# Retiming of the attention pipeline: placement of the row-max turns, the attend stage and the unit finish in the per-engine queues

A Trainium2 kernel in raw Bass, reviewed for correctness before it was run.

## The reference

~~~python
import numpy as np
import jax
import jax.numpy as jnp
def _softmax(x, axis=-1):
    return jax.nn.softmax(x, axis=axis)
def _gelu(x):
    return jax.nn.gelu(x, approximate=True)
def _silu(x):
    return jax.nn.silu(x)
def _sigmoid(x):
    return jax.nn.sigmoid(x)
def _layernorm(x, axis=-1, eps=1e-05):
    m = jnp.mean(x, axis=axis, keepdims=True)
    v = jnp.var(x, axis=axis, keepdims=True)
    return (x - m) / jnp.sqrt(v + eps)
def _scatter_add(tgt, idx, src, axis=0):
    return tgt.at[idx].add(src)
def _segment_sum(src, seg, n):
    return jax.ops.segment_sum(src, seg, n)
kernel_name = 'mk_xattn_ffn_d1_seqx_r4_3b9cda'
def setup_inputs(seed: int=0):
    np.random.seed(seed)
    _w = jnp.asarray
    def _rec_inputs():
        import jax
        import jax.numpy as jnp
        _rk = jax.random.key(seed)
        x = -0.0002928 + 1 * jax.random.normal(jax.random.fold_in(_rk, 1), (8, 256, 512), jnp.float32)
        _lenS = 256 - jax.random.randint(jax.random.fold_in(_rk, 7), (8,), 0, max(1, 256 // 4) + 1, jnp.int32)
        _lenS2 = 256 - jax.random.randint(jax.random.fold_in(_rk, 8), (8,), 0, max(1, 256 // 4) + 1, jnp.int32)
        _ctx_2048P = jax.random.normal(jax.random.fold_in(_rk, 11), (8, 16, 512), jnp.float32)
        _ctx_2048c = jax.random.dirichlet(jax.random.fold_in(_rk, 511), 0.3 * jnp.ones((16,), jnp.float32), (8, 256))
        _ctx_2048t = jnp.einsum('bsk,bkd->bsd', _ctx_2048c, _ctx_2048P)
        _ctx_2048t = _ctx_2048t * jax.lax.rsqrt(jnp.mean(jnp.square(_ctx_2048t)) + 1e-12) * 0.953939
        ctx_2048 = -1.39393e-06 + 0.999914 * (_ctx_2048t + 0.3 * jax.random.normal(jax.random.fold_in(_rk, 611), (8, 256, 512), jnp.float32))
        _validS = jnp.arange(256)[None, :] < _lenS[:, None]
        _validS2 = jnp.arange(256)[None, :] < _lenS2[:, None]
        _causal = jnp.tril(jnp.ones((256, 256), dtype=bool))
        mask_Bx1x2048_fk1 = jnp.where(jnp.ones((8, 1, 512), dtype=bool), 1.0, 0.0).astype(jnp.float32)
        return (x, ctx_2048, mask_Bx1x2048_fk1)
    x, ctx_2048, mask_Bx1x2048_fk1 = _rec_inputs()
    def _L0_xattn_setup():
        import math
        import jax, jax.numpy as jnp
        import numpy as np
        SIZE = 256
        HEADS = 16
        HEAD_DIM = SIZE // HEADS
        B, T, S = (2, 512, 512)
        NEG = 1000000.0
        key = jax.random.key(seed)
        ks = jax.random.split(key, 10)
        target = jax.random.normal(ks[0], (B, SIZE, T), dtype=jnp.float32)
        source = jax.random.normal(ks[1], (B, SIZE, S), dtype=jnp.float32)
        target_mask = (jax.random.uniform(ks[2], (B, 1, T)) > 0.1).astype(jnp.float32)
        source_mask = (jax.random.uniform(ks[3], (B, 1, S)) > 0.1).astype(jnp.float32)
        scale = 1.0 / math.sqrt(SIZE)
        Wq = jax.random.normal(ks[4], (SIZE, SIZE), dtype=jnp.float32) * scale
        Wk = jax.random.normal(ks[5], (SIZE, SIZE), dtype=jnp.float32) * scale
        Wv = jax.random.normal(ks[6], (SIZE, SIZE), dtype=jnp.float32) * scale
        bq = jax.random.normal(ks[7], (SIZE,), dtype=jnp.float32) * 0.01
        bk = jax.random.normal(ks[8], (SIZE,), dtype=jnp.float32) * 0.01
        bv = jax.random.normal(ks[9], (SIZE,), dtype=jnp.float32) * 0.01
        return {'target': target, 'source': source, 'target_mask': target_mask, 'source_mask': source_mask, 'Wq': Wq, 'bq': bq, 'Wk': Wk, 'bk': bk, 'Wv': Wv, 'bv': bv}
    _L0_xattn_all = _L0_xattn_setup()
    _L0_xattn_in = {k: v for k, v in _L0_xattn_all.items() if k in ('Wq', 'bq', 'Wk', 'bk', 'Wv', 'bv')}
    del _L0_xattn_all
    def _L0_ffn_setup():
        import jax, jax.numpy as jnp
        import numpy as np
        B, S, H, I, E, NS, TOPK = (2, 256, 512, 352, 8, 1, 2)
        SCALE = 1.0
        key = jax.random.key(seed)
        ks = jax.random.split(key, 8)
        init = lambda k, shp: jax.random.normal(k, shp, dtype=jnp.float32) * 0.02
        return dict(x=jax.random.normal(ks[0], (B, S, H), dtype=jnp.float32), router_w=init(ks[1], (E, H)), shared_gate=init(ks[2], (I, H)), shared_up=init(ks[3], (I, H)), shared_down=init(ks[4], (H, I)), w_gate=init(ks[5], (E, I, H)), w_up=init(ks[6], (E, I, H)), w_down=init(ks[7], (E, H, I)))
    _L0_ffn_all = _L0_ffn_setup()
    _L0_ffn_in = {k: v for k, v in _L0_ffn_all.items() if k in ('router_w', 'shared_gate', 'shared_up', 'shared_down', 'w_gate', 'w_up', 'w_down')}
    del _L0_ffn_all
    return {'x': x, 'ctx_2048': ctx_2048, 'mask_Bx1x2048_fk1': mask_Bx1x2048_fk1, 'L0_xattn_Wq': _L0_xattn_in['Wq'], 'L0_xattn_bq': _L0_xattn_in['bq'], 'L0_xattn_Wk': _L0_xattn_in['Wk'], 'L0_xattn_bk': _L0_xattn_in['bk'], 'L0_xattn_Wv': _L0_xattn_in['Wv'], 'L0_xattn_bv': _L0_xattn_in['bv'], 'L0_ffn_router_w': _L0_ffn_in['router_w'], 'L0_ffn_shared_gate': _L0_ffn_in['shared_gate'], 'L0_ffn_shared_up': _L0_ffn_in['shared_up'], 'L0_ffn_shared_down': _L0_ffn_in['shared_down'], 'L0_ffn_w_gate': _L0_ffn_in['w_gate'], 'L0_ffn_w_up': _L0_ffn_in['w_up'], 'L0_ffn_w_down': _L0_ffn_in['w_down']}
def reference(x, ctx_2048, mask_Bx1x2048_fk1, L0_xattn_Wq, L0_xattn_bq, L0_xattn_Wk, L0_xattn_bk, L0_xattn_Wv, L0_xattn_bv, L0_ffn_router_w, L0_ffn_shared_gate, L0_ffn_shared_up, L0_ffn_shared_down, L0_ffn_w_gate, L0_ffn_w_up, L0_ffn_w_down):
    import jax
    import jax.numpy as jnp
    def _L0_xattn_ref(target, source, target_mask, source_mask, Wq, bq, Wk, bk, Wv, bv):
        import math
        import jax, jax.numpy as jnp
        import numpy as np
        SIZE = 256
        HEADS = 16
        HEAD_DIM = SIZE // HEADS
        B, T, S = (2, 512, 512)
        NEG = 1000000.0
        b, _, t = target.shape
        s = source.shape[-1]
        q = jnp.einsum('oc,bct->bot', Wq, target) + bq[None, :, None]
        k = jnp.einsum('oc,bcs->bos', Wk, source) + bk[None, :, None]
        v = jnp.einsum('oc,bcs->bos', Wv, source) + bv[None, :, None]
        q = q.reshape(b, HEADS, HEAD_DIM, t)
        k = k.reshape(b, HEADS, HEAD_DIM, s)
        v = v.reshape(b, HEADS, HEAD_DIM, s)
        dot = jnp.einsum('bhdt,bhds->bhts', q, k) / math.sqrt(HEAD_DIM)
        mask = target_mask[:, :, :, None] * source_mask[:, :, None, :]
        dot = mask * dot - (1.0 - mask) * NEG
        amap = jax.nn.softmax(dot, axis=-1) * mask
        out = jnp.einsum('bhts,bhds->bhdt', amap, v)
        return out.reshape(b, HEADS * HEAD_DIM, t)
    def _L0_ffn_ref(x, router_w, shared_gate, shared_up, shared_down, w_gate, w_up, w_down):
        import jax, jax.numpy as jnp
        import numpy as np
        B, S, H, I, E, NS, TOPK = (2, 256, 512, 352, 8, 1, 2)
        SCALE = 1.0
        Bs, Ss, Hs = x.shape
        flat = x.reshape(-1, Hs)
        N = flat.shape[0]
        g = flat @ shared_gate.T
        u = flat @ shared_up.T
        shared_out = jax.nn.sigmoid(g) * u @ shared_down.T
        logits = flat @ router_w.T
        weights = jax.nn.softmax(logits, axis=-1)
        top_w, top_idx = jax.lax.top_k(weights, TOPK)
        top_w = top_w * SCALE
        comb = jnp.zeros_like(weights).at[jnp.arange(N)[:, None], top_idx].add(top_w)
        xb = flat.astype(jnp.bfloat16)
        wg = w_gate.astype(jnp.bfloat16)
        wu = w_up.astype(jnp.bfloat16)
        wd = w_down.astype(jnp.bfloat16)
        ge = jnp.einsum('nh,eih->nei', xb, wg)
        ue = jnp.einsum('nh,eih->nei', xb, wu)
        he = jax.nn.sigmoid(ge) * ue
        de = jnp.einsum('nei,ehi->neh', he, wd)
        routed = (comb.astype(jnp.bfloat16)[:, :, None] * de).astype(jnp.float32).sum(axis=1)
        return x + shared_out.reshape(Bs, Ss, Hs) + routed.reshape(Bs, Ss, Hs)
    x = x + _L0_xattn_ref(_layernorm(x, axis=-1), ctx_2048, mask_Bx1x2048_fk1, mask_Bx1x2048_fk1, L0_xattn_Wq, L0_xattn_bq, L0_xattn_Wk, L0_xattn_bk, L0_xattn_Wv, L0_xattn_bv)
    x = x + _L0_ffn_ref(_layernorm(x, axis=-1), L0_ffn_router_w, L0_ffn_shared_gate, L0_ffn_shared_up, L0_ffn_shared_down, L0_ffn_w_gate, L0_ffn_w_up, L0_ffn_w_down)
    return x
_drawn_inputs = setup_inputs
def setup_inputs(seed=0):
    import zlib
    import numpy as np
    out = dict(_drawn_inputs(seed))
    spreads = {}
    factors = {'L0_xattn_bv': 7.111,
     'L0_ffn_router_w': 6.552,
     'L0_ffn_shared_gate': 24.332,
     'L0_ffn_w_gate': 8.0,
     'L0_ffn_w_up': 5.625,
     'L0_ffn_w_down': 5.622}
    for name, (base, spread) in spreads.items():
        noise = np.random.default_rng([zlib.crc32(name.encode()), seed]).standard_normal(out[name].shape)
        drawn = base * np.exp(spread * noise) if base else spread * noise
        out[name] = jnp.asarray(drawn.astype(out[name].dtype))
    for name, factor in factors.items():
        out[name] = (out[name] * factor).astype(out[name].dtype)
    return out
~~~

## The kernel before

This version passed the check below.

Parts that the change does not touch are left out, as marked.

~~~python
import concourse.bass as bass
from concourse import mybir
from contextlib import ExitStack
F32 = mybir.dt.float32
BF = mybir.dt.bfloat16
U32 = mybir.dt.uint32
I32 = mybir.dt.int32
ALU = mybir.AluOpType
ACT = mybir.ActivationFunctionType
AX = mybir.AxisListType
B = 8
T = 512
NU = 16
NG = 32
NE = 8
NTILE = 39
NP = 20
NPRE = 3
NX = 105
NK = 108
QP = (0, 0, 1, 1, 0, 2)
KP = (0, 1, 0, 1, 2, 0)
SP = (0, .4, 2.0, 2.8)
STP = (.8, 1.2, 1.6, 2.4)
AVP = 3.2
IW = (128, 128, 96)
class Queue:
    def __init__(self):
        self.items = []
    def at(self, when, emit):
        self.items.append((when, len(self.items), emit))
    def run(self, eng):
        for _, _, emit in sorted(self.items, key=lambda x: x[:2]):
# ... lines 34 to 41 left out
def xattn_moe(nc, x, ctx, mask, maskc, wqkv, bqk, bv, sg, su, sd, we, out):
    prt = nc.dram_tensor("scr_parts", (NU, 2, 128, 3, T), BF, kind="Internal").ap()
    auxq = nc.dram_tensor("scr_auxq", (B, 9, T), BF, kind="Internal").ap()
    auxk = nc.dram_tensor("scr_auxk", (B, 12, T), BF, kind="Internal").ap()
    sums = nc.dram_tensor("scr_sums", (NU, 8, T), F32, kind="Internal").ap()
    recs = nc.dram_tensor("scr_recs", (NU, 128, 32), F32, kind="Internal").ap()
    xs = nc.dram_tensor("scr_xs", (256 * NP, T), BF, kind="Internal").ap()
    ys = nc.dram_tensor("scr_ys", (128 * NTILE, T), BF, kind="Internal").ap()
    stack = ExitStack()
    with stack:
        def sb(name, shape, dt):
            return stack.enter_context(nc.sbuf_tensor(name, shape, dt))
        def sem(name):
            return stack.enter_context(nc.semaphore(name))
        X = sb("X", [128, 16, T], F32)
        ident = sb("ident", [128, 128], F32)
        identb = sb("identb", [128, 128], BF)
        SW = sb("SW", [128, 4384], F32)
        sgw = SW[:, 0:1440].rearrange("p (k i) -> p k i", k=4)
        suw = SW[:, 1440:2848].rearrange("p (k i) -> p k i", k=4)
        sdw = SW[:, 2848:4384].rearrange("p (k i) -> p k i", k=3)
        YB0 = sb("YB0", [128, 8, T], BF)
        BIG = sb("BIG", [128, 8, 4352], BF)
        big = BIG[:, :, :].rearrange("p e n -> p (e n)")
        QK = big[:, 0:24576].rearrange("p (a b c d) -> p a b c d", a=3, b=2, c=8)
        late = big[:, 24576:34816].bitcast(F32)
        VT = late[:, 0:4096].rearrange("p (a b c d) -> p a b c d", a=2, b=4, c=16)
        FB = late[:, 4096:5120].rearrange("p (a t) -> p a t", a=2)
        E = sb("E", [128, 4, 4, T], F32)
        CT = sb("CT", [128, 2, 2, T], F32)
        XN = sb("XN", [128, 2, 2, T], F32)
        WP = sb("WP", [128, 3072], F32)
        WQ = WP[:, 0:1536].rearrange("p (a b c) -> p a b c", a=3, b=2)
        PT = WP[:, 1536:3072].bitcast(BF).rearrange("p (a b c) -> p a b c", a=2, b=3)
        ML = sb("ML", [128, 2, 4, T], F32)
        MB, U, A = ML[:, 0, 0:2, :], ML[:, 0, 2:4, :], ML[:, 1, 0:2, :]
        RB, T1 = ML[:, 1, 2, :], ML[:, 1, 3, :]
        bvB = sb("bvB", [128, 256], F32)
        bqkc = sb("bqkc", [128, 4], F32)
        smc = sb("smc", [128, 32], F32)
        TM = sb("TM", [128, B, 32], F32)
        zero = sb("zero", [128, 1], F32)
        mhalf = sb("mhalf", [128, 4], F32)
        MX = sb("MX", [128, 2, 16], F32)
        NR = sb("NR", [128, 16], F32)
        NMP = sb("NMP", [128, 2, 4, 12], BF)
        NT = sb("NT", [12, T], BF)
        SM = sb("SM", [128, 32], F32)
        RC = sb("RC", [128, 32], F32)
        ST6 = sb("ST6", [128, 4, 6], F32)
        MV = sb("MV", [128, 4, 2], F32)
        VE = sb("VE", [128, 4], F32)
        R0 = sb("R0", [128, 4], F32)
        RT = sb("RT", [128, 4], F32)
        RR = sb("RR", [128, 2, 4], F32)
        NMR = sb("NMR", [128, 2, 4], F32)
        iotai = sb("iotai", [128, NTILE], I32)
        iotaf = sb("iotaf", [128, NTILE], F32)
        rev8 = sb("rev8", [128, 8], F32)
        M8 = sb("M8", [128, 16, 2], F32)
        SL = sb("SL", [128, 2, 16], U32)
        ET = sb("ET", [128, NTILE], I32)
        PS = stack.enter_context(nc.psum_tensor("PS", [128, 8, T], F32))
        AVB, MIS = 6, 7
        misb = PS[0:12, MIS, :].bitcast(BF)
        qkf = QK[:, :, :, :, :].rearrange("p a b c d -> p (a b c d)")
        ef = E[:, :, :, :].rearrange("p a b c -> p (a b c)")
        MK = ef[:, 1536:1568]
        Z = ef[:, 1568:1664].rearrange("p (k t) -> p k t", k=3)
        ZP = ef[:, 1664:1808].bitcast(BF).rearrange("p (r k t) -> p r k t", r=3, k=3)
        yT = [E[:, b, :, :] for b in range(4)]
        TH = WP[:, 2048:3072].rearrange("p (a n) -> p a n", a=2)
        Y = [CT[:, :, :, :].rearrange("p a b n -> p (a b) n"), XN[:, :, :, :].rearrange("p a b n -> p (a b) n")]
        YBF = [YB0[:, 0:4, :], YB0[:, 4:8, :]] + [ML[:, 0, 2 * i:2 * i + 2, :].rearrange("p a t -> p (a t)").bitcast(BF)
                                                  .rearrange("p (a t) -> p a t", a=4) for i in range(2)]
        HS = WP[:, 0:2048].rearrange("p (r a n) -> p r a n", r=2, a=2)
        HS2 = ML[:, 1, :, :]
        H2 = (3, 0, 1, 2)
        at = [2944]
        def table(shape, dt=F32, rows=128):
            n = 1
            for k in shape:
                n *= k
            v = late[0:rows, at[0]:at[0] + n]
            at[0] += n
            if dt is not F32:
                v = v.bitcast(dt)
            return v if len(shape) == 1 else v.rearrange("p (a b) -> p a b", a=shape[0])
        LG = table([T], rows=8)
        LT, LE = table([4, 8]), table([4, 8])
        LM, LS = table([4]), table([4])
        EQ = table([4, 8])
        OH = [table([16, 8]), table([16, 8])]
        MM, PF, TT, S0, S1, PO = (table([16, 8]) for _ in range(6))
        CM = late[:, at[0] - 512:at[0] - 512 + 8 * NTILE].rearrange("p (a b) -> p a b", b=8)
        NI = table([8], I32)
        TC, I0, I1, BX = (table([8]) for _ in range(4))
        SF = table([16])
        EF = table([NTILE])
        tri, ones = table([128]), table([128])
        rv = rev8[:, :].rearrange("p (o a) -> p o a", o=1).broadcast_to([128, 4, 8])
        cf = CT[:, :, :, :].rearrange("p a b n -> p (a b n)").bitcast(BF)
        xf = XN[:, :, :, :].rearrange("p a b n -> p (a b n)").bitcast(BF)
        XS = [cf[:, 1024 * i:1024 * i + 1024].rearrange("p (a n) -> p a n", a=2) for i in range(2)]
        XT = [cf[:, 2048 + 1024 * i:3072 + 1024 * i].rearrange("p (k n) -> p k n", k=4) for i in range(2)]
        YS = [xf[:, 1024 * i:1024 * i + 1024].rearrange("p (a n) -> p a n", a=2) for i in range(2)]
        HT = [xf[:, 2048 + 768 * i:2816 + 768 * i].rearrange("p (k n) -> p k n", k=3) for i in range(2)]
        HE = E[:, 2, 0, 0:384].bitcast(BF).rearrange("p (a n) -> p a n", a=2)
        GB = E[:, 0, 0:4, :].rearrange("p a t -> p (a t)").bitcast(BF).rearrange("p (a t) -> p a t", a=8)
        def qb(u):
            return (u % 3 - 1) % 3
        s = {n: sem(n) for n in (
            "we", "fill", "fz", "tr", "M", "rt", "sc", "yb", "xt", "xte", "g2", "th2", "h2", "d2", "de2", "ga", "hp", "ht", "hte",
            "w1", "w2", "tm", "fr0", "fr1", "pt0", "pt1",
            "w", "sw", "msk", "ax", "axw", "id", "vt1", "cst", "S", "mx", "nm", "nmt", "nmc", "ST", "ex", "av",
            "ave", "mm", "me", "qk", "vv", "vs", "fr", "pt", "sr", "rc", "rw", "rb", "a", "lnA", "lnP", "lnB", "xn",
            "dch", "pch", "ach", "gu", "te", "th", "h", "lg", "dn", "de", "ba", "y", "le", "rx", "out", "c1")}
        s_x = [sem(f"x{i}") for i in range(B)]
        s_ct = [sem(f"ct{i}") for i in range(2)]
        s_mb = [sem(f"mb{i}") for i in range(2)]
        s_pw = [sem(f"pw{i}") for i in range(2)]
        s_ld = [sem(f"ld{i}") for i in range(3)]
        s_nl = [sem(f"nl{i}") for i in range(2)]
        s_u = [sem(f"u{i}") for i in range(2)]
        s_ys = [sem(f"ys{i}") for i in range(2)]
        s_xs = [sem(f"xs{i}") for i in range(2)]
        s_g = [sem(f"gth{i}") for i in range(8)]
        pe, act, dve, pool, sp = (Queue() for _ in range(5))
        dch, pch = Chain(s["dch"]), Chain(s["pch"])
        uses = []
        for w in range(NU):
            uses += [(w - 3 + 8.6 / 32, ("q", w)), (w - 3 + 16.6 / 32, ("k", w)), (w - 2 + 28.6 / 32, ("v", w))]
        for g in range(NG):
            uses.append(((g // 2 - 1 + 24.5 / 32) if g % 2 == 0 else (g // 2 + 4.5 / 32), ("n", g)))
        uses.sort()
        mi = {name: i for i, (_, name) in enumerate(uses)}
        mt = {name: t for t, name in uses}
        def load_x(b):
            return lambda e: e.dma_start(X[:, 2 * b:2 * b + 2, :], x[b].rearrange("(o p) t -> p o t", p=128))\
                .then_inc(s_x[b], 16)
        def load_source(e, b):
            e.dma_start(CT[:, b % 2, :, :], ctx[b].rearrange("(o p) t -> p o t", p=128)).then_inc(s_ct[b % 2], 16)
        def load_mask(e, b):
            e.dma_start(MB[:, b % 2, :], mask[b:b + 1, :].broadcast_to([128, T])).then_inc(s_mb[b % 2], 16)
        def load_one(e):
            load_x(1)(e)
            load_source(e, 1)
            load_mask(e, 1)
        def sp_setup(e):
            e.dma_start(MK[:, :], mask.rearrange("b (c t) -> (b c) t", t=32)).then_inc(s["msk"], 16)
            load_x(0)(e)
            e.dma_start(WQ[:, 0, :, :], wqkv[:, 0]).then_inc(s["w"], 16)
            e.dma_start(bqkc[:, :], bqk).then_inc(s["w"], 16)
            load_source(e, 0)
            e.dma_start(WQ[:, 1, :, :], wqkv[:, 1]).then_inc(s["w1"], 16)
            load_mask(e, 0)
            load_one(e)
            e.wait_ge(s["ax"], 1)
            for r, (p, k) in enumerate([(0, 0), (1, 0), (2, 0)] + [(p, 1) for p in QP]):
                e.dma_start(auxq[:, r, :].rearrange("b (c t) -> b c t", t=32), ZP[:, p, k, :]).then_inc(s["axw"], 16)
            for r, p in enumerate(KP):
                e.dma_start(auxk[:, 3 + r, :].rearrange("b (c t) -> b c t", t=32), ZP[:, p, 2, :])\
                    .then_inc(s["axw"], 16)
            e.dma_start(auxk[:, 0:3, :].rearrange("b r t -> b (r t)"), ef[0:8, 0:768].bitcast(BF))\
                .then_inc(s["axw"], 16)
            e.dma_start(auxk[:, 9:12, :].rearrange("b r t -> b (r t)"), ef[0:8, 768:1536].bitcast(BF))\
                .then_inc(s["axw"], 16)
            e.dma_start(WQ[:, 2, :, :], wqkv[:, 2]).then_inc(s["w2"], 16)
            e.dma_start(bvB[:, :], bv.broadcast_to([128, 256])).then_inc(s["cst"], 16)
            e.dma_start(smc[:, :], maskc).then_inc(s["cst"], 16)
        def fill_slots(i):
            def f(e):
                if i == 0:
                    e.wait_ge(s["fz"], 1)
                e.dma_start(xs[256 * i:256 * i + 256].rearrange("(a p) t -> p a t", p=128), YB0[:, 0:2, :])\
                    .then_inc(s["fill"], 16)
            return f
        for i in range(NP):
            sp.at(3.27 + .5 * i, fill_slots(i))
        def load_tm(e):
            m8 = mask.rearrange("b (c t) -> b c t", t=32)
            for b in range(B):
                e.dma_start(TM[:, b, :], m8[b:b + 1].broadcast_to([8, 16, 32])).then_inc(s["tm"], 16)
        sp.at(0.01, load_tm)
        for b in range(2, B):
            sp.at(2 * b - 6 + .02, load_x(b))
        def load_shared(e):
            e.dma_start(SW[:, 0:1440], sg).then_inc(s["sw"], 16)
            e.dma_start(SW[:, 1440:2848], su).then_inc(s["sw"], 16)
            e.dma_start(SW[:, 2848:4384], sd).then_inc(s["sw"], 16)
        sp.at(10.02, load_shared)
        sp.at(-20, sp_setup)
        def load_expert(i):
            def emit(e):
                e.dma_start(BIG[:, i, :], we[i]).then_inc(s["we"], 16)
            return emit
        def pool_setup(e):
            e.memset(mhalf[:, :], -0.5)
            e.memset(zero[:, :], 0.0)
            e.memset(YB0[:, 0:2, :], 0.0).then_inc(s["fz"], 1)
            e.memset(ident[:, :], 0.0).then_inc(s["id"], 1)
            e.wait_ge(s["id"], 1)
            e.affine_select(out=ident[:, :], in_=ident[:, :], compare_op=ALU.not_equal, fill=1.0, base=0,
                            pattern=[[-1, 128]], channel_multiplier=1).then_inc(s["id"], 1)
            e.memset(identb[:, :], 0.0).then_inc(s["id"], 1)
            e.wait_ge(s["id"], 3)
            e.affine_select(out=identb[:, :], in_=identb[:, :], compare_op=ALU.not_equal, fill=1.0, base=0,
                            pattern=[[-1, 128]], channel_multiplier=1).then_inc(s["id"], 1)
            e.iota(iotai[:, :], [[1, NTILE]], base=0, channel_multiplier=0).then_inc(s["id"], 1)
            e.wait_ge(s["id"], 5)
            e.tensor_copy(iotaf[:, :], iotai[:, :]).then_inc(s["id"], 1)
            e.wait_ge(s["id"], 6)
            e.tensor_scalar(rev8[:, :], iotaf[:, 0:8], -1.0, 8.0, ALU.mult, ALU.add).then_inc(s["id"], 1)
        pool.at(-20, pool_setup)
        def dve_setup(e):
            e.memset(VT[:, :, :, :, :], 1.0).then_inc(s["vt1"], 1)
        dve.at(-10.5, dve_setup)
        def dve_aux(e):
            e.memset(ef[0:8, 0:768].bitcast(BF), -1000.0)
            e.memset(ef[0:8, 768:1536].bitcast(BF), 1.0)
            e.wait_ge(s["msk"], 16)
            e.tensor_scalar(Z[:, 0, :], MK[:, :], -1.0, -1000.0, ALU.add, ALU.mult)
            e.tensor_scalar(Z[:, 1, :], MK[:, :], 1.0, None, ALU.mult)
            dch.step(e, e.tensor_scalar(Z[:, 2, :], MK[:, :], -1.0, 1000000.0, ALU.add, ALU.mult))
            dch.step(e, e.tensor_copy(ZP[:, 0, :, :], Z[:, :, :]))
            dch.step(e, e.tensor_tensor(Z[:, :, :], Z[:, :, :], ZP[:, 0, :, :], ALU.subtract))
            dch.step(e, e.tensor_copy(ZP[:, 1, :, :], Z[:, :, :]))
            e.tensor_tensor(ZP[:, 2, :, :], Z[:, :, :], ZP[:, 1, :, :], ALU.subtract).then_inc(s["ax"], 1)
        dve.at(-15, dve_aux)
        def norm(n, tA, tP, tB, tN):
            k = 2 if n < 8 else 4
            x0 = 2 * n if n < 8 else 4 * (n - 8)
            def stage_a(e):
                if n < 8:
                    e.wait_ge(s_x[n], 16)
                else:
                    e.wait_ge(s["a"], 4 * (n - 7))
                if n:
                    e.wait_ge(s["lnB"], n)
                for i in range(k):
                    dch.step(e, e.bn_stats(ST6[:, i, :], X[:, x0 + i, :]))
                for i in range(k):
                    ins = e.bn_aggr(MV[:, i, :], ST6[:, i, :])
                dch.step(e, ins)
                e.tensor_scalar(VE[:, 0:k], MV[:, 0:k, 1], 1e-5, None, ALU.add).then_inc(s["lnA"], 1)
            def stage_p(e):
                e.wait_ge(s["lnA"], n + 1)
                if n:
                    e.wait_ge(s["lnB"], n)
                e.tensor_tensor(R0[:, 0:k], VE[:, 0:k], mhalf[:, 0:k], ALU.pow).then_inc(s["lnP"], 1)
            def stage_b(e):
# ... lines 293 to 398 left out
                    dst = QK[:, qb(w), i, :, :]
                    src = prt[w, i].rearrange("(h d) r t -> r d h t", d=16)
                    for j in range(6):
                        e.dma_start(dst[16 * j:16 * j + 16], src[parts[j]]).then_inc(done, 16)
                e.dma_start(QK[96:105, qb(w), 0, :, :],
                            auxq[b].rearrange("r (o t) -> r o t", o=1).broadcast_to([9, 8, T])).then_inc(done, 16)
                e.dma_start(QK[96:108, qb(w), 1, :, :],
                            auxk[b].rearrange("r (o t) -> r o t", o=1).broadcast_to([12, 8, T])).then_inc(done, 16)
            sp.at(w - 2 + 1 / 32, emit)
        def project_v(w):
            b, half = w // 2, w % 2
            name = ("v", w)
            t0 = mt[name]
            def mm(j):
                def emit(e):
                    if j == 0:
                        e.wait_ge(s["me"], mi[name])
                        e.wait_ge(s_ct[b % 2], 16 * (b // 2 + 1))
                        if w == 0:
                            e.wait_ge(s["w2"], 16)
                    st = 2 * half + j
                    for kt in range(2):
                        ins = e.matmul(PS[:, MIS, 256 * j:256 * j + 256], CT[:, b % 2, kt, 128 * st:128 * st + 128],
                                       WQ[:, 2, kt, :], start=(kt == 0), stop=(kt == 1))
                    if j == 1:
                        ins.then_inc(s["mm"], 1)
                return emit
            pe.at(t0, mm(0))
            pe.at(t0 + 4 / 32, mm(1))
            def evac(e):
                e.wait_ge(s["mm"], mi[name] + 1)
                if w == 0:
                    e.wait_ge(s["cst"], 32)
                    e.wait_ge(s["vt1"], 1)
                if b >= 2:
                    e.wait_ge(s["av"], 16 * (b - 1))
                for j in range(2):
                    ins = e.tensor_tensor(VT[:, b % 2, 2 * half + j, :, 0:16],
                                          PS[:, MIS, 256 * j:256 * j + 256].rearrange("p (h d) -> p h d", d=16),
                                          bvB[:, :].rearrange("p (h d) -> p h d", d=16), ALU.add)
                    if j == 0:
                        ins.then_inc(s["vv"], 1)
                ins.then_inc(s["me"], 1)
            dve.at(t0 + 5.2 / 32, evac)
            def scale(e):
                e.wait_ge(s["vv"], w + 1)
                e.wait_ge(s["me"], mi[name] + 1)
                for j in range(2):
                    st = 2 * half + j
                    v = VT[:, b % 2, st, :, 0:16]
                    m = smc[:, 4 * b + st:4 * b + st + 1].rearrange("p (a c) -> p a c", a=1).broadcast_to([128, 16, 16])
                    ins = e.tensor_tensor(v, v, m, ALU.mult)
                    ins.then_inc(s["vs"], 1)
            pool.at(t0 + 5.5 / 32, scale)
        def load_ctx(b):
            def emit(e):
                e.wait_ge(s["mm"], mi["v", 2 * b - 3] + 1)
                load_source(e, b)
                e.wait_ge(s["fr0"], 2 * b - 2)
                e.wait_ge(s["fr1"], 2 * b - 2)
                load_mask(e, b)
            sp.at(mt["v", 2 * b - 3] + 4 / 32, emit)
        def scores_max(g):
            u, h0 = g // 2, 4 * (g % 2)
            t0 = g / 2 - 1
            for n in range(16):
                hh, tt = n // 4, n % 4
                N = 16 * g + n
                def mm(e, hh=hh, tt=tt, n=n, N=N):
                    if n == 0 and g % 2 == 0:
                        e.wait_ge(s_ld[u % 3], 14 * 16 * (u // 3 + 1))
                    if N >= 2:
                        e.wait_ge(s["mx"], N - 1)
                    e.matmul(PS[:, N % 2, :], QK[0:NX, qb(u), 0, h0 + hh, 128 * tt:128 * tt + 128],
                             QK[0:NX, qb(u), 1, h0 + hh, :], start=True, stop=True).then_inc(s["S"], 1)
                def mx(e, hh=hh, tt=tt, n=n, N=N):
                    e.wait_ge(s["S"], N + 1)
                    e.tensor_reduce(MX[:, g % 2, 4 * tt + hh:4 * tt + hh + 1], PS[:, N % 2, :], AX.X, ALU.max)\
                        .then_inc(s["mx"], 1)
                pe.at(t0 + (n - n % 4 + SP[n % 4]) / 32, mm)
                dve.at(t0 + (n + .9) / 32, mx)
            def split(e):
                e.wait_ge(s["mx"], 16 * (g + 1))
                if g:
                    e.wait_ge(s["nm"], g)
                else:
                    e.wait_ge(s["ax"], 1)
                if g >= 2:
                    e.wait_ge(s["mm"], mi["n", g - 2] + 1)
                p = NMP[:, g % 2, :, :]
                r = NR[:, :].rearrange("p (t h) -> p t h", t=4)
                dch.step(e, e.tensor_scalar(NR[:, :], MX[:, g % 2, :], -1.0, None, ALU.mult))
                dch.step(e, e.tensor_copy(p[:, :, 0:4], r))
                dch.step(e, e.tensor_tensor(r, r, p[:, :, 0:4], ALU.subtract))
                dch.step(e, e.tensor_copy(p[:, :, 4:8], r))
                e.tensor_tensor(p[:, :, 8:12], r, p[:, :, 4:8], ALU.subtract).then_inc(s["nm"], 1)
            dve.at(t0 + 16.5 / 32, split)
            def turn(e):
                e.wait_ge(s["me"], mi["n", g])
                e.wait_ge(s["nm"], g + 1)
                if g == 0:
                    e.wait_ge(s["id"], 4)
                for tt in range(4):
                    ins = e.transpose(misb[:, 128 * tt:128 * tt + 128], NMP[:, g % 2, tt, :], identb[:, :])
                ins.then_inc(s["mm"], 1)
            pe.at(mt["n", g], turn)
            def evac(e):
                e.wait_ge(s["mm"], mi["n", g] + 1)
                if g:
                    e.wait_ge(s_nl[(g - 1) % 2], 16 * ((g - 1) // 2 + 1))
                e.activation(NT[:, :], misb[:, 0:T], ACT.Copy).then_inc(s["me"], 1)
                e.wait_ge(s["me"], mi["n", g] + 1)
                e.wait_ge(s_ld[u % 3], 14 * 16 * (u // 3 + 1))
                e.dma_start(QK[NX:NK, qb(u), 0, h0:h0 + 4, :], NT[:, :]).then_inc(s_nl[g % 2], 16)
            act.at(mt["n", g] + 1.2 / 32, evac)
        def attend(g):
            u, h0, b = g // 2, 4 * (g % 2), g // 4
            t0 = g / 2
            for st in range(4):
                for hh in range(4):
                    k = 16 * g + 4 * st + hh
                    xi = k // 2
                    def mm(e, st=st, hh=hh, k=k, xi=xi):
                        if st == 0 and hh == 0:
                            e.wait_ge(s_nl[g % 2], 16 * (g // 2 + 1))
                        if k % 2 == 0 and xi >= 2:
                            e.wait_ge(s["ex"], xi - 1)
                        ins = e.matmul(PS[:, 2 + 2 * (xi % 2) + k % 2, :],
                                       QK[0:NK, qb(u), 1, h0 + hh, 128 * st:128 * st + 128],
                                       QK[0:NK, qb(u), 0, h0 + hh, :], start=True, stop=True)
                        if k % 2 == 1:
                            ins.then_inc(s["ST"], 1)
                    pe.at(t0 + (4 * st + STP[hh]) / 32, mm)
                for j in range(2):
                    xi = 8 * g + 2 * st + j
                    def ex(e, st=st, j=j, xi=xi):
                        e.wait_ge(s["ST"], xi + 1)
                        if 4 * g + st >= 4:
                            e.wait_ge(s["av"], 4 * g + st - 3)
                        elif xi == 0:
                            e.wait_ge(s["axw"], 17 * 16)
                        bank = 2 + 2 * (xi % 2)
                        e.activation(E[:, st, 2 * j:2 * j + 2, :], PS[:, bank:bank + 2, :], ACT.Exp)\
                            .then_inc(s["ex"], 1)
                    act.at(t0 + (4 * st + 2 * j + 2) / 32, ex)
                def av(e, st=st):
                    e.wait_ge(s["ex"], 2 * (4 * g + st) + 2)
                    if st == 0:
                        if g:
                            e.wait_ge(s["ave"], g)
                        if g % 4 == 0:
                            e.wait_ge(s["vs"], 4 * (b + 1))
                    for hh in range(4):
                        ins = e.matmul(PS[32 * hh:32 * hh + 32, AVB, :],
                                       VT[:, b % 2, st, 4 * (g % 4) + hh, :], E[:, st, hh, :],
                                       start=(st == 0), stop=(st == 3))
                    ins.then_inc(s["av"], 1)
                pe.at(t0 + (4 * st + 4 + AVP) / 32, av)
            def evac(e):
                e.wait_ge(s["av"], 4 * g + 4)
                if g >= 2:
                    e.wait_ge(s_u[g % 2], 80 * (g // 2))
                e.activation(U[:, g % 2, :], PS[:, AVB, :], ACT.Copy).then_inc(s["ave"], 1)
            act.at(t0 + 20.2 / 32, evac)
            def move(e):
                e.wait_ge(s["ave"], g + 1)
                if g % 2 == 0 and u >= 2:
                    e.wait_ge(s["a"], u - 1)
                if u == 0 and g == 0:
                    e.wait_ge(s["ax"], 1)
                for hh in range(4):
                    r = 64 * (g % 2) + 16 * hh
                    e.dma_start(A[r:r + 16, u % 2, :], U[32 * hh:32 * hh + 16, g % 2, :]).then_inc(s_u[g % 2], 16)
                e.dma_start(sums[u, h0:h0 + 4], U[16:128:32, g % 2, :]).then_inc(s_u[g % 2], 16)
            sp.at(t0 + 21.5 / 32, move)
        def finish_unit(u):
            b, o = u // 2, u % 2
            t0 = u + 1 + 6 / 32
            def read(e):
                e.wait_ge(s_u[0], 80 * (u + 1))
                e.wait_ge(s_u[1], 80 * (u + 1))
                if u:
                    e.wait_ge(s["rc"], u)
                e.dma_start(SM[:, :], sums[u].rearrange("h (c t) -> (h c) t", t=32)).then_inc(s["sr"], 16)
            sp.at(t0 + 3 / 32, read)
            def recip(e):
                e.wait_ge(s["sr"], 16 * (u + 1))
                if u:
                    e.wait_ge(s["rw"], 16 * u)
                if u == 0:
                    e.wait_ge(s["tm"], 16 * B)
                dch.step(e, e.reciprocal(RC[:, :], SM[:, :]))
                e.tensor_tensor(RC[:, :], RC[:, :], TM[:, b, :], ALU.mult).then_inc(s["rc"], 1)
            dve.at(t0 + 14.9 / 32, recip)
            def spread(e):
                e.wait_ge(s["rc"], u + 1)
                e.dma_start(recs[u], RC[:, :]).then_inc(s["rw"], 16)
                e.wait_ge(s["rw"], 16 * (u + 1))
                if u:
                    e.wait_ge(s["a"], u)
                e.dma_start(RB[:, :], recs[u].rearrange("(h o c) t -> h o (c t)", o=1, c=16)
                            .broadcast_to([8, 16, T])).then_inc(s["rb"], 16)
            sp.at(t0 + 16.5 / 32, spread)
            def add(e):
                e.wait_ge(s["rb"], 16 * (u + 1))
                e.wait_ge(s_u[0], 80 * (u + 1))
                e.wait_ge(s_u[1], 80 * (u + 1))
                e.wait_ge(s["xn"], b + 1)
                pch.step(e, e.tensor_tensor(RB[:, :], A[:, u % 2, :], RB[:, :], ALU.mult))
                e.tensor_tensor(X[:, u, :], X[:, u, :], RB[:, :], ALU.add).then_inc(s["a"], 1)
            pool.at(t0 + 24 / 32, add)
        norm(0, -12, -12, -11, -11)
        norm(1, -1.5, -1.45, -1.4, -1.35)
        for b in range(2, B):
            norm(b, 2 * b - 5 + .70, 2 * b - 5 + .75, 2 * b - 4 + .31, 2 * b - 4 + .40)
        for w in range(NU):
            project_qk(w, 0)
            project_qk(w, 1)
            project_v(w)
            load_unit(w)
        for b in range(2, B):
            load_ctx(b)
        for g in range(NG):
            scores_max(g)
            attend(g)
        for u in range(NU):
            finish_unit(u)
        seq = [("T", 0, 0), ("T", 0, 1), ("T", 1, 0), ("G", 0, 2), ("T", 1, 1), ("G", 0, 0), ("T", 2, 0), ("R", 0),
               ("G", 1, 2), ("T", 2, 1), ("T", 3, 0), ("R", 1), ("T", 3, 1), ("G", 2, 2), ("R", 2), ("G", 3, 2), ("R", 3),
               ("G", 0, 1), ("C",), ("G", 1, 0), ("G", 1, 1)]
        seq += [("D", 0, nt) for nt in range(NPRE)] + [("G", 2, 0), ("G", 2, 1), ("G", 3, 0), ("G", 3, 1)]
        last = [("D", blk, nt) for blk in range(4) for nt in range(4)][NPRE:]
        guq = [q for q in seq if q[0] in "TG"]
        gi = {q: i for i, q in enumerate(guq)}
        tq = {q: i for i, q in enumerate([q for q in guq if q[0] == "T"])}
        hq = {q: i for i, q in enumerate([q for q in guq if q[0] == "G"])}
        dq = {q: i for i, q in enumerate([q for q in seq + last if q[0] in "RDC"])}
        ndq = len(dq) - len(last)
        tuse = {blk: gi["T", blk, 1] for blk in range(4)}
        base, dt_ = 17.0, 1 / 32
        tb = base + len(seq) * dt_ + 1
        def when(item):
            if item in last:
                return tb + NP + 2.1 + last.index(item) * 2.5
            if item in (("R", 3), ("C",)):
                return base + (seq.index(item) + 1.2) * dt_
            return base + seq.index(item) * dt_
        def wait_pair(e, q):
            i = gi[q] - 2
            if i >= 0:
                p = guq[i]
                if p[0] == "T":
                    e.wait_ge(s["te"], tq[p] + 1)
                else:
                    e.wait_ge(s["h"], hq[p] + 1)
        def bc(ap, n=4):
            return ap.rearrange("p (a o) -> p a o", o=1).broadcast_to([128, n, 8])
        def turn_block(blk, j):
            item = ("T", blk, j)
            pair = 2 * (gi[item] % 2)
            def mm(e):
                if blk == 0 and j == 0:
                    e.wait_ge(s["mx"], 16 * NG)
                    e.wait_ge(s["ex"], 8 * NG)
                    e.wait_ge(s["ave"], NG)
                    e.wait_ge(s["me"], len(uses))
                wait_pair(e, item)
                e.wait_ge(s["xn"], 8 + blk + 1)
                for k in (2 * j, 2 * j + 1):
                    for nt in range(4):
                        ins = e.transpose(PS[:, pair + k % 2, 128 * nt:128 * nt + 128],
                                          Y[blk % 2][:, nt, 128 * k:128 * k + 128], ident[:, :])
                ins.then_inc(s["gu"], 1)
            pe.at(when(item), mm)
            def evac(e):
                e.wait_ge(s["gu"], gi[item] + 1)
                if blk == 0 and j == 0:
                    e.wait_ge(s["av"], 4 * NG)
                e.activation(yT[blk][:, 2 * j:2 * j + 2, :], PS[:, pair:pair + 2, :], ACT.Copy).then_inc(s["te"], 1)
            act.at(when(item) + .5 * dt_, evac)
        def shared_gate_up(blk, it):
            item = ("G", blk, it)
            pair = 2 * (gi[item] % 2)
            w = IW[it]
            def mm(c, k):
                def f(e):
                    if c == 0 and k == 0:
                        wait_pair(e, item)
                        e.wait_ge(s["te"], 2 * (blk + 1))
                        if blk == 0:
                            e.wait_ge(s["sw"], 48)
                    wide = w + 8 if it == 2 and c == 0 else w
                    ins = e.matmul(PS[0:wide, pair + c, :], (sgw, suw)[c][:, k, 128 * it:128 * it + wide],
                                   yT[blk][:, k, :], start=(k == 0), stop=(k == 3))
                    if c == 1 and k == 3:
# ... lines 694 to 713 left out
            def hidden(e):
# ... lines 715 to 723 left out
                else:
# ... lines 725 to 727 left out
                    else:
                        e.wait_ge(s["mm"], len(uses))
                        e.wait_ge(s_pw[0], 16 * NU)
                        dst = HS[0:w, blk, it, :]
# ... lines 732 to 1109 left out
def kernel(**inputs):
# ... lines 1111 to 1139 left out
    args = {n: nc.dram_tensor(f"in_{n}", v.shape, mybir.dt.from_np(v.dtype), kind="ExternalInput").ap()
            for n, v in arrays.items()}
    out = nc.dram_tensor("out_0", (8, 256, 512), F32, kind="ExternalOutput").ap()
# ... lines 1143 to 1146 left out
~~~

## The change

The kernel sorts each engine's instructions by a nominal time, so the numbers passed to `at` decide the program order. This version moves the transposes of the negated row maxima earlier, to just after the shared PSUM bank `MIS` should be free. It then starts `attend` and `finish_unit` four slots (4/32 of a unit) sooner. The aim is to shorten the latency from scores to residual add while leaving the arithmetic, buffers and semaphore counts unchanged.

~~~diff
--- before.py
+++ after.py
@@ -171,9 +171,9 @@
         uses = []
         for w in range(NU):
             uses += [(w - 3 + 8.6 / 32, ("q", w)), (w - 3 + 16.6 / 32, ("k", w)), (w - 2 + 28.6 / 32, ("v", w))]
         for g in range(NG):
-            uses.append(((g // 2 - 1 + 24.5 / 32) if g % 2 == 0 else (g // 2 + 4.5 / 32), ("n", g)))
+            uses.append(((g // 2 - 1 + 22 / 32) if g % 2 == 0 else (g // 2 + 2.5 / 32), ("n", g)))
         uses.sort()
         mi = {name: i for i, (_, name) in enumerate(uses)}
         mt = {name: t for t, name in uses}
         def load_x(b):
@@ -512,9 +512,9 @@
                 e.dma_start(QK[NX:NK, qb(u), 0, h0:h0 + 4, :], NT[:, :]).then_inc(s_nl[g % 2], 16)
             act.at(mt["n", g] + 1.2 / 32, evac)
         def attend(g):
             u, h0, b = g // 2, 4 * (g % 2), g // 4
-            t0 = g / 2
+            t0 = g / 2 - 4 / 32
             for st in range(4):
                 for hh in range(4):
                     k = 16 * g + 4 * st + hh
                     xi = k // 2
@@ -572,9 +572,9 @@
                 e.dma_start(sums[u, h0:h0 + 4], U[16:128:32, g % 2, :]).then_inc(s_u[g % 2], 16)
             sp.at(t0 + 21.5 / 32, move)
         def finish_unit(u):
             b, o = u // 2, u % 2
-            t0 = u + 1 + 6 / 32
+            t0 = u + 1 + 2 / 32
             def read(e):
                 e.wait_ge(s_u[0], 80 * (u + 1))
                 e.wait_ge(s_u[1], 80 * (u + 1))
                 if u:
~~~

## The check

The check is the build for the chip, then a run in the instruction-level simulator with its race detector on. The run must end, and the outputs must be finite and agree with the reference within bounds. The ways it can end:

A. it passes
B. a data race: two accesses to the same memory (SBUF, PSUM or DRAM) that nothing orders, a PSUM bank conflict among them
C. a semaphore race: a wait that different increments can meet, or an increment or clear that is not ordered with a wait and can change what the wait sees
D. deadlock or hang: instructions wait on each other for ever, whether the build finds the cycle, the simulator stops, or the run times out
E. NaN or inf turns up in an output or on the way
F. wrong values: finite, but they differ from the reference by more than the check allows
G. a read of memory that was never written or still holds another tile's data, or an access out of bounds
H. the build refuses the kernel: no space, an operand or instruction that the hardware rules do not allow, or a check of the builder such as low-precision accumulation
I. the chip stops the program with an error

## The review, before the run

Only queue positions change. Operands, shapes, dtypes, increments and wait values are the same. The risks are therefore a cyclic wait, or a hazard that was covered only by the old program order. Times below are in 1/32 of a unit, modulo 32.

**Bank MIS (7).** `uses` fixes `mi`, so its order must match the PE order.
- Old order: n-odd 4.5, q 8.6, k 16.6, n-even 24.5, v 28.6.
- New order: n-odd 2.5, q 8.6, k 16.6, n-even 22, v 28.6. The sequence is the same, so every `mi` is unchanged.
- n-odd: the last v matmul is at 0.6 and its DVE evacuation at 1.8. `split` of the odd group is at 0.5. The turn at 2.5 follows all three.
- n-even: `split` is at 16.5. The turn waits `e.wait_ge(s["me"], mi["n", g])`, which is k's evacuation. `project_qk` is left out. If it follows `project_v` (matmuls at +0 and +4, evacuation at +5.2), it ends at 20.6 and 21.8, just before 22.
- A k matmul placed after 22 would deadlock. So would a DVE evacuation behind the max at 22.9, or an ACT evacuation behind the one at 23.2. **This is the least trusted place.**
- The turn at 22 ties exactly with the odd group's score n=6. Insertion order puts the turn first, and either order works.

**Attend on PE.**
- The shift is a multiple of four slots, so the interleave with scores (0, .4, 2.0, 2.8 against .8, 1.2, 1.6, 2.4, 3.2) is preserved.
- Even groups start at 28.8, after the NT DMA issued at 23.2. Odd groups start at 12.8, after 3.7. `s_nl[g % 2]` gates both with 16*(g//2+1), one DMA per group.
- QK rows 0..104 are covered by the `s_ld` wait in `scores_max`, earlier on PE.
- Banks 2–5 wait `ex`. Bank 6 waits `ave`. `E` reuse waits `av` at 4g+st-3. All move together.

**VT.** The first `av` of a batch is now at 3.2 and needs `vs` ≥ 4(b+1). The second V half is scaled on Pool at 28.6+5.5 = 34.1, which is 2.1. The margin falls from 5.1 to 1.1 slots, but the producer still comes first. The semaphore protects the data. V's overwrite waits `av` ≥ 16(b-1), which is now met sooner.

**SP order.**
- Visible per-unit sequence: load_ctx .6, load_unit 1, odd move 1.5, read 5, even move 17.5, spread 18.5. This is the old relative order.
- Only `fill_slots` at 8.64 changes sides with `read`, and the two share nothing.
- Moves follow `ave`: 17.5 after 16.2, and 1.5 after .2. Each move gives 5×16 = 80, matching `80 * (u + 1)`.

**Finish.**
- `recip` at 16.9 follows `read` at 5. `spread` at 18.5 follows `recip`. `add` at 26 follows `spread`.
- RB reuse waits `a` ≥ u. A reuse waits `a` ≥ u-1. SM waits `rc`. RC waits `rw`.
- `recip` nearly ties with a score max, as it did before. Neither needs the other.

**Startup and tail.** The first Exp waits `axw` for 17 DMAs (9+6+2). `recip(0)` waits `tm` for 128. The late phase waits final `mx`, `ex`, `ave` and `me` totals, none of which changed.

**Lost implicit ordering.** Moved work only gains position ahead of other work, and its visible hazards all have explicit waits. `Chain.step` is called while the sorted queue is emitted, so its counts should follow the new order, although the class itself is not shown.

**Numerics and build.** The operations, reduction order and operands are identical. There are no new allocations, dtypes or unwritten reads.

Every visible wait of a moved item on another queue item points to a strictly earlier nominal time, which rules out a cycle among them. The remaining doubt is the unseen k projection.

Chances: A 83%, B 4%, C 2%, D 7%, E 1%, F 1%, G 1%, H 1%, I 0%.

Forecast: A

## The result

The version passed the check.

## An earlier try

An earlier version of this change deadlocked:

~~~text
DeadlockException: Deadlock detected!
simulate(): machine quiescent with 16 timeline(s) still parked — deadlock:
  core 0 I-1028: parked on SemWait { wait: SyncWait { sync_type: semaphore, id: 144, ant_name: Some("me"), wait_mode: sem_ge_imm, wait_value: Some(7), wait_reg: None }, receive_overhead_ns: 12 }
  core 0 I-11858: parked on SemWait { wait: SyncWait { sync_type: semaphore, id: 144, ant_name: Some("me"), wait_mode: sem_ge_imm, wait_value: Some(7), wait_reg: None }, receive_overhead_ns: 8 }
  core 0 I-128: parked on SemWait { wait: SyncWait { sync_type: semaphore, id: 125, ant_name: Some("pt1"), wait_mode: sem_ge_imm, wait_value: Some(3), wait_reg: None }, receive_overhead_ns: 0 }
  core 0 I-7757: parked on SemWait { wait: SyncWait { sync_type: semaphore, id: 143, ant_name: Some("mm"), wait_mode: sem_ge_imm, wait_value: Some(8), wait_reg: None }, receive_overhead_ns: 8 }
  core 0 I-7759: parked on DeviceAcquire { device: Engine { engine: Activation, component: WAIT_STAGE }, role: OTHER, parts: DeviceParts { mask: 65535, mode: 0 } }
[cut]
~~~

From that version to this one:

~~~diff
--- before.py
+++ after.py
@@ -166,19 +166,19 @@
         s_ys = [sem(f"ys{i}") for i in range(2)]
         s_xs = [sem(f"xs{i}") for i in range(2)]
         s_g = [sem(f"gth{i}") for i in range(8)]
         pe, act, dve, pool, sp = (Queue() for _ in range(5))
         dch, pch = Chain(s["dch"]), Chain(s["pch"])
         uses = []
         for w in range(NU):
             uses += [(w - 3 + 8.6 / 32, ("q", w)), (w - 3 + 16.6 / 32, ("k", w)), (w - 2 + 28.6 / 32, ("v", w))]
         for g in range(NG):
-            uses.append(((g // 2 - 1 + 20.5 / 32) if g % 2 == 0 else (g // 2 + 2.5 / 32), ("n", g)))
+            uses.append(((g // 2 - 1 + 22 / 32) if g % 2 == 0 else (g // 2 + 2.5 / 32), ("n", g)))
         uses.sort()
         mi = {name: i for i, (_, name) in enumerate(uses)}
         mt = {name: t for t, name in uses}
         def load_x(b):
             return lambda e: e.dma_start(X[:, 2 * b:2 * b + 2, :], x[b].rearrange("(o p) t -> p o t", p=128))\
                 .then_inc(s_x[b], 16)
         def load_source(e, b):
             e.dma_start(CT[:, b % 2, :, :], ctx[b].rearrange("(o p) t -> p o t", p=128)).then_inc(s_ct[b % 2], 16)
         def load_mask(e, b):
~~~

## Which parts matter

Each of these was run through the same check:

- the change without its part at lines 175 to 175 (from `uses.append(((g // 2 - 1 + 24.5 / 32) if g % 2 == 0 else (g // 2 + 4.5`) of the kernel before: passed the check
- the change without its part at lines 516 to 516 (from `t0 = g / 2`) of the kernel before: deadlocked ("DeadlockException: Deadlock detected! / simulate(): machine quiescent with 37 timeline(s) still parked — deadlock: /   core 0 I-11925: parked on SemWait { wait: SyncWait { sync_type: semaphore, id: 144, ant_name: Some("me"), wait_mode: sem_ge_imm, wait_value: Some(17), wait_reg: None }, receive_overhead_ns: 8 }")
- the change without its part at lines 576 to 576 (from `t0 = u + 1 + 6 / 32`) of the kernel before: passed the check

## Why

The change moves queue positions only; operands, increments and wait values stay the same in the printed code. A moved item can break the program by losing an order that no wait protects, or by blocking its in-order queue ahead of the item that would release it. The runs test two places of the second kind.

**SP queue: `read` against the odd group's `move`.**
- For odd g, `sp.at(t0 + 21.5 / 32, move)` with `t0 = g / 2 - 4 / 32` lands at u+1+1.5/32.
- `sp.at(t0 + 3 / 32, read)` with `t0 = u + 1 + 2 / 32` lands at u+1+5/32.
- `read` waits `e.wait_ge(s_u[1], 80 * (u + 1))`. In the visible code only `move` of odd groups raises `s_u[1]`, by 5×16 = 80 per group.
- The old positions were 5.5 and 9, so the same gap of 3.5 slots is kept.

The run without the `attend` part shows how tight this is. There `move` stays at 5.5 while `read` is at 5. For u = 0, `read` (the waiter, earlier on SP) needs 80 on `s_u[1]`, and `move` for g = 1 (the holder) stands behind it on the same queue. SP can never reach the holder.

That run deadlocked. The one wait printed is `me` at 17. In the sorted `uses`, k of w = 4 has index 16 and n of g = 4 has index 17, so 17 means that k's evacuation never signalled. This looks like a consequence of the stopped SP queue. The path between the two runs through lines left out.

The run without the `finish_unit` part keeps `move` at 1.5 and `read` at 9, and it passed. The `finish_unit` shift therefore depends on the `attend` shift, but not the reverse.

**Bank MIS: the even turn against k's projection.**
- The even turn waits `e.wait_ge(s["me"], mi["n", g])`. For g = 0, `mi` is 7: q0, k0, q1, k1, v0, q2 and k2 come first. It needs k2's evacuation, the seventh `me`.
- The earlier try had this turn at 20.5 and its ACT evacuation at 21.7. Nothing else differed, and it deadlocked with waits on `me` 7 and `mm` 8.
- `me` 7 is the turn's own wait; two instructions are parked on that value, and the turn is the one that the printed code accounts for. `mm` 8 is the ACT evacuation waiting for that turn. The split of g = 2 also waits for `mm` 8, but DVE cannot reach it while PE is stopped at the turn.
- So k2's evacuation, or the matmuls that feed it, stood behind one of these two on PE or ACT, or behind other work that waits on them.

`project_qk` is left out. If it follows `project_v`, the second half of k is at 20.6 on PE, just behind 20.5. Its evacuation is at 21.8, just behind 21.7 if it runs on ACT. Either order closes the cycle. On the same assumption, both holders come first at 22 and 23.2. The runs do not tell which of these occurred.

The index order of `uses` is the same at 20.5, 22 and 24.5. The fault was thus in the place of the turn or its evacuation among other queue items, and not in the `mi` numbering.

**What the `uses` part contributes.** Without it the turns stay at 24.5 and 4.5 while `attend` starts at 28.8 and 12.8. The turns still precede the first matmul that waits `s_nl`, and that run passed. The part is not needed for correctness.

**Data hazards.** `E` is held by `av`, banks 2 to 5 by `ex`, bank 6 by `ave` and V by `vs`. These waits are unchanged, so a moved item stalls on them instead of running early. The full run ended with correct values and no race reported.

Not settled: any turn position between 20.5 and 22 (not run), and the contents of the omitted lines.

## On a chip

The pass does not show that the shorter scores-to-add latency appears on a chip; nothing shown measures time. The Trainium skill's architecture overview says engines run in parallel and synchronise only through semaphores, so the nominal times act through instruction order and the `mi` numbers taken from it. The SP cycle above does not depend on durations, and neither would the bank MIS cycle as described.

## The review in hindsight

The forecast was right. For the SP queue the deciding step was the list "odd move 1.5, read 5", with the counts of 80 beside it. For bank MIS it was the check that the even turn at 22 follows k's second half and evacuation. The review named that spot least trusted and said what would deadlock there. The earlier try, with the turn at 20.5, failed at that turn.

One point was left unsaid, though the forecast did not need it. The review treated the four-slot shifts as moving together without saying that one depends on the other. `read` at 5 is safe only because `move` left 5.5; the run without the `attend` part deadlocked. Subtracting each shift alone from the SP list would have shown this.

## What to carry to other kernels

When queue order comes from nominal times, a retiming can leave every semaphore count intact and still deadlock. For each moved item that waits, find the item that signals it and confirm that the signaller does not stand behind the waiter, or behind something waiting on it, in any in-order queue.
When several shifts come together, test each one alone: here the `finish_unit` shift needed the `attend` shift. Keeping the index order of a shared bank's uses is not enough, because the earlier try kept it and still deadlocked.
